# A change to a kernel

A Trainium2 kernel in raw Bass. Each change is traced through the code before it is run; then its result is given, and at the end why.

## The kernel

This version passes the check below. Parts that the changes do not touch are left out, as marked.

~~~python
from contextlib import ExitStack
import concourse.bass as bass
from concourse import mybir
P = 128
F32 = mybir.dt.float32
I32 = mybir.dt.int32
ALU = mybir.AluOpType
ACT = mybir.ActivationFunctionType
AX_X = mybir.AxisListType.X
DVE = mybir.EngineType.DVE
LN_EPS = 1e-5
RING = 16
HALF = RING // 2
FREED = 4
SPAN = 2 * RING
SELS = 8
SUMS = 4
GROUP = 7
ROUTED = 2
class Chain:
    def __init__(self, eng, sem):
        self.eng, self.sem, self.n, self.loop = eng, sem, 0, None
    def value(self):
        if self.loop is None:
            return self.n
        i, start, per = self.loop
        return i * per + self.n
    def __call__(self, ins):
        self.n += 1
        ins.then_inc(self.sem, 1)
        self.eng.wait_ge(self.sem, self.value())
    def enter(self, i, per):
        self.loop = (i, self.n, per)
    def leave(self, passes):
        _, start, per = self.loop
        assert self.n - start == per, (self.n - start, per)
        self.n, self.loop = start + per * passes, None
def gnn_moe(nc, x, src_rows, dst_rows, weight_rows, src_cols, dst_cols, weight_cols, epsilon,
            w1t, w2t, gnn_rows, g1t, beta1t, wr, br, ln_gt, ln_bt, expert_w1, expert_w2,
            expert_bias, consts, out):
    NODES, D = x.shape
    NT = NODES // P
    NG = NT // GROUP
    ET = src_rows.shape[0]
    STEPS = ET + NT - 1
    PASSES = STEPS // RING
    BORDER_PASSES = (NT - 1) // RING
    SPANS = ET // SPAN
    REST_PASSES = (ET - SPANS * SPAN) // RING
    HID = w1t.shape[1]
    DC, HC = D // P, HID // P
    E, _, FF = expert_w1.shape
    FC = FF // P
    SLOT_TILES = (ROUTED * NODES + E * (P - 1)) // P
    BOUND = 512
    assert ET % RING == 0 and (NT - 1) % RING == 0 and NG * GROUP == NT and D == 256 and FF == 1024
    x_scratch = nc.dram_tensor("normed_nodes", (NODES, D), F32, kind="Internal").ap()
    SLOT_W = D + 2
    slot_in = nc.dram_tensor("slot_inputs", (SLOT_TILES * P, SLOT_W), F32, kind="Internal").ap()
    with ExitStack() as ctx:
        def sb(name, shape, dt=F32):
            return ctx.enter_context(nc.sbuf_tensor(name, shape, dt))
        def sem(name):
            return ctx.enter_context(nc.semaphore(name))
        region_a = sb("region_a", [P, E * DC * FF])
        region_b = sb("region_b", [P, E * FC * D])
        agg = sb("agg", [P, NT * D])
        const = sb("const", [P, 4 * P + 2])
        ident, before, iota, ones = (const[:, n * P:(n + 1) * P] for n in range(4))
        bank = [ctx.enter_context(nc.psum_tensor(f"bank{n}", [P, BOUND], F32)) for n in range(8)]
        xn = region_a[:, 0:NT * D]
        used = [0]
        def carve(n, dt=F32):
            at = used[0]
            used[0] += n
            assert used[0] <= E * FC * D
            view = region_b[:, at:at + n]
            return view if dt is F32 else view.bitcast(dt)
# ... lines 79 to 94 left out
        empty_slot = sb("empty_slot", [P, SLOT_W])
        ln_eps = sb("ln_eps", [P, 1])
        COLS = STEPS + RING
        src_sb, lo_sb = carve(COLS, I32), carve(COLS, I32)
        rel_sb, wgt_sb, dstf = carve(COLS), carve(COLS), carve(ET)
        dst_sb = carve(ET, I32)
        gathered = carve(RING * D).rearrange("p (r d) -> p r d", r=RING)
        select = carve(SELS * P).rearrange("p (r d) -> p r d", r=SELS)
        staged = carve(2 * RING, I32)
        border = carve(5 * P)
        border_rows = carve(3 * P)
        border_at = carve(1, I32)
        stats = carve(GROUP * 6)
        moments = carve(GROUP * 2)
        rstd = carve(GROUP)
        at = NT * D
        views = []
        for width in (HID, HID, D, D, D, D, D, D, 6, 2, 1):
# ... lines 113 to 116 left out
        used[0] = 0
        scores, onehot0, onehot1, both, work, running, other = (carve(NT * E) for _ in range(7))
        per_token = [carve(NT) for _ in range(4)]
        ahead = [carve(E) for _ in range(5)]
        ends = carve(P * E)
        expert_f = carve(P)
        row_stage = carve(GROUP * ROUTED * SLOT_W).rearrange("p (k c d) -> p k c d", k=GROUP, c=ROUTED)
        token_ids = carve(NT, I32)
        place_stage = carve(GROUP * ROUTED, I32)
        used_agg = [0]
# ... lines 127 to 134 left out
        bias = carve_agg(2 * (FF + D)).rearrange("p (r d) -> p r d", r=2)
# ... lines 136 to 139 left out
        w2_all = region_b
        s_const = sem("const_loaded")
        s_edges = sem("edges_loaded")
        s_x = sem("x_loaded")
        s_dve = sem("dve_step")
        s_sqrt_in = sem("variance_ready")
        s_sqrt = sem("deviation_ready")
        s_xn = sem("normed_ready")
        s_xn_stored = sem("normed_stored")
        s_dstf = sem("dst_float_ready")
        s_bcast = sem("first_dst_spread")
# ... lines 151 to 155 left out
        s_staged = sem("indices_staged")
        s_gather = [sem(f"gathered{n}") for n in range(RING)]
        s_select = sem("selection_ready")
        s_partial = sem("partial_sum_ready")
        s_added = sem("partial_sum_added")
        s_claimed = sem("slots_claimed")
        s_param = sem("parameters_loaded")
        s_zero = sem("zero_tile_ready")
        s_cleared = sem("slots_cleared")
        s_xg = sem("x_tile_loaded")
        s_x1 = sem("x1_ready")
        s_node = sem("node_layer_step")
        s_x1_stored = sem("x1_stored")
# ... lines 169 to 175 left out
        s_wait = sem("pool_waited")
        s_settle = sem("dve_settled")
        s_weights = sem("expert_weights_loaded")
        s_xin = [sem(f"slot_rows_loaded{r}") for r in range(2)]
        s_bias = [sem(f"bias_loaded{r}") for r in range(2)]
        s_xt, s_xs, s_f1, s_hb, s_ht, s_ge, s_f2, s_ys = (sem(n) for n in (
            "slot_rows_turned", "slot_rows_scaled", "up_ready", "up_biased", "up_turned", "gelu_ready", "down_ready", "down_biased"))
# ... lines 183 to 187 left out
        def group_rows(dram, g):
            return dram[bass.ds(g * (GROUP * P), GROUP * P), :].rearrange("(t p) d -> p t d", p=P)
        def tiled(view):
            return view.rearrange("p (t d) -> p t d", d=D)
        PER_TILE = 13
        LOOKED = 2
        PAIRS = (SLOT_TILES - LOOKED) // 2
        @block.sync
        def _(sp):
            for src, dst in ((dst_cols, dst_sb), (src_cols, src_sb[:, NT - 1:STEPS]), (weight_cols, wgt_sb[:, NT - 1:STEPS])):
                sp.dma_start(dst, src).then_inc(s_edges, 16)
            sp.dma_start(const[:, :], consts).then_inc(s_const, 16)
            sp.dma_start(tiled(xn), x.rearrange("(t p) d -> p t d", p=P)).then_inc(s_x, 16)
            for g in range(NG):
                sp.wait_ge(s_xn, g + 1)
                sp.dma_start(group_rows(x_scratch, g), tiled(xn[:, g * GROUP * D:(g + 1) * GROUP * D])).then_inc(s_xn_stored, 16)
            params = ((w1_sb[:, :].rearrange("p (c n) -> p c n", c=DC), w1t.rearrange("(c p) n -> p c n", p=P)),
                      (w2_sb[:, :].rearrange("p (c n) -> p c n", c=HC), w2t.rearrange("(c p) n -> p c n", p=P)),
# ... lines 206 to 208 left out
                      (eps_col, epsilon.to_broadcast([P, 1])))
            for dst, src in params:
                sp.dma_start(dst, src).then_inc(s_param, 16)
            sp.wait_ge(s_zero, 3)
            sp.dma_start(slot_in.rearrange("(t p) d -> p t d", p=P),
                         empty_slot[:, :].rearrange("p (t d) -> p t d", t=1).to_broadcast([P, SLOT_TILES, SLOT_W])).then_inc(s_cleared, 16)
            sp.dma_start(out[NODES:NODES + P, :], empty_slot[:, 0:D]).then_inc(s_cleared, 16)
            def node_rows(dram, t):
                return dram[bass.ds(t * P, P), :]
            sp.dma_start(x_tile, node_rows(x, 0)).then_inc(s_xg, 16)
            with sp.Fori(0, NT - 1) as t:
                sp.wait_ge(s_x1, t + 1)
                sp.dma_start(node_rows(out, t), x_tile).then_inc(s_x1_stored, 16)
                sp.wait_ge(s_x1_stored, t * 16 + 16)
                sp.wait_ge(s_y, t + 1)
                sp.dma_start(x_tile, node_rows(x, t + 1)).then_inc(s_xg, 16)
            sp.wait_ge(s_x1, NT)
            sp.dma_start(node_rows(out, NT - 1), x_tile).then_inc(s_x1_stored, 16)
            sp.wait_ge(s_routed, 1)
            for e in range(E):
                sp.dma_start(w1_all[:, e * DC * FF:(e + 1) * DC * FF].rearrange("p (c n) -> p c n", c=DC),
                             expert_w1[e].rearrange("(c p) n -> p c n", p=P)).then_inc(s_weights, 16)
            for k in range(GROUP):
                sp.wait_ge(s_sent[k], 16 * ROUTED * NG)
            sp.wait_ge(s_x1_stored, 16 * NT)
            for e in range(E):
                sp.dma_start(w2_all[:, e * FC * D:(e + 1) * FC * D].rearrange("p (c n) -> p c n", c=FC),
                             expert_w2[e].rearrange("(c p) n -> p c n", p=P)).then_inc(s_weights, 16)
            def load_rows(j, r):
                sp.dma_start(x_in[:, r, :], slot_in[bass.ds(j * P, P), 0:D]).then_inc(s_xin[r], 16)
            def load_meta(j, r):
                sp.dma_start(meta[:, r, :], slot_in[bass.ds(j * P, P), D:SLOT_W]).then_inc(s_meta[r], 16)
            def load_bias(j, r):
                e = sp.value_load(tile_expert[0:1, bass.ds(j, 1)], min_val=0, max_val=E - 1)
                sp.dma_start(bias[:, r, :], expert_bias[bass.ds(e, 1), :].to_broadcast([P, FF + D])).then_inc(s_bias[r], 16)
            AHEAD = 2 * LOOKED
            def slot_tile(j, r, m):
                load_more = not isinstance(j, int) or j + AHEAD < SLOT_TILES
                if load_more:
                    sp.wait_ge(s_xt, j + LOOKED + 1)
                    load_rows(j + AHEAD, r)
                more = load_more or j + LOOKED < SLOT_TILES
                if more:
                    sp.wait_ge(s_ys, j + 2)
                    load_bias(j + LOOKED, r)
                sp.wait_ge(s_y_added[r], m * 16 + 16)
                if more:
                    load_meta(j + LOOKED, r)
                    sp.sem_inc(s_y_free, 1)
            for j in range(LOOKED):
                load_rows(j, j)
                load_meta(j, j)
                load_bias(j, j)
            for j in range(LOOKED):
                sp.wait_ge(s_xt, j + 1)
                load_rows(j + LOOKED, j)
            SP_PAIRS = (SLOT_TILES - AHEAD) // 2
# ... lines 266 to 270 left out
            for r in range(2):
                sp.wait_ge(s_y_added[r], 16 * ((SLOT_TILES + 1 - r) // 2))
        @block.scalar
        def _(act):
            for g in range(NG):
                act.wait_ge(s_sqrt_in, g + 1)
                nc.scalar.activation(rstd[:, :], moments[:, 1::2], ACT.Sqrt).then_inc(s_sqrt, 1)
            act.wait_ge(s_param, 160)
            act.wait_ge(s_zero, 2)
            def deviation(t, n):
                act.wait_ge(s_var, t * 4 + n + 1)
                nc.scalar.activation(n_rstd, n_moments[:, 1:2], ACT.Sqrt, bias=ln_eps[:, :]).then_inc(s_dev, 1)
            def node_tile(t):
                act.wait_ge(s_h0t, t + 1)
                nc.scalar.copy(h0t, bank[4][:, 0:D]).then_inc(s_h0c, 1)
                deviation(t, 0)
                act.wait_ge(s_z1t, t + 1)
                for c in range(HC):
                    ins = nc.scalar.activation(act1t[:, c * P:(c + 1) * P], bank[6][:, c * P:(c + 1) * P], ACT.Relu,
                                               bias=beta1_col[:, c:c + 1], scale=g1_col[:, c:c + 1])
                ins.then_inc(s_a1, 1)
                deviation(t, 1)
                deviation(t, 2)
                act.wait_ge(s_yt, t + 1)
                nc.scalar.copy(yt, bank[4][:, 0:D]).then_inc(s_yc, 1)
                deviation(t, 3)
            act.wait_ge(s_plan, 1)
            with act.Fori(0, NT) as t:
                node_tile(t)
            act.wait_ge(s_shift, 1)
            nc.scalar.activation(scores, work, ACT.Exp).then_inc(s_exp, 1)
            def slot_tile(j):
                for half in range(2):
                    act.wait_ge(s_ht, j * 2 + half + 1)
                    nc.scalar.activation(hid_t[:, half * BOUND:(half + 1) * BOUND], bank[half][:, :], ACT.Gelu).then_inc(s_ge, 1)
            with act.Fori(0, PAIRS) as i:
                for r in range(2):
                    slot_tile(i * 2 + r)
            for j in range(2 * PAIRS, SLOT_TILES):
                slot_tile(j)
        @block.gpsimd
        def _(pool):
            nc.gpsimd.memset(empty_slot[:, 0:D + 1], 0.0).then_inc(s_zero, 1)
            nc.gpsimd.memset(ln_eps[:, :], LN_EPS).then_inc(s_zero, 1)
            pool.wait_ge(s_border_at, 1)
            for n, rows in enumerate((src_rows, dst_rows, weight_rows)):
                dst = border_rows[:, n * P:(n + 1) * P]
                pool.indirect_dma_start(dst[0:NT - 1, :] if n == 2 else dst[0:NT - 1, :].bitcast(I32), None, rows,
                                        bass.IndirectOffsetOnAxis(ap=border_at[0:NT - 1, :], axis=0)).then_inc(s_border_rows, 16)
            pool.wait_ge(s_xn_stored, 16 * NG)
            pool.wait_ge(s_plan, 1)
            with pool.Fori(0, PASSES // 2) as pair:
                for half in range(4):
                    i, first = pair * 2 + half // 2, half % 2 * HALF
                    now = staged[:, half * HALF:(half + 1) * HALF]
                    nc.gpsimd.tensor_copy(now, src_sb[:, bass.ds(i * RING + first, HALF)]).then_inc(s_staged, 1)
                    pool.wait_ge(s_staged, pair * 4 + half + 1)
                    for k in range(first, first + HALF):
                        if k % FREED == 0:
                            pool.wait_ge(s_partial, i * RING + k + FREED)
                            pool.sem_inc(s_wait, 1)
                        pool.indirect_dma_start(gathered[:, k, :], None, x_scratch,
                                                bass.IndirectOffsetOnAxis(ap=now[:, k - first:k - first + 1], axis=0)).then_inc(s_gather[k], 16)
            pool.wait_ge(s_cleared, 32)
            with pool.Fori(0, NG) as g:
                for k in range(GROUP):
                    pool.wait_ge(s_row, g * GROUP + k + 1)
                    pool.sem_inc(s_wait, 1)
                    for c in range(ROUTED):
                        at = place_stage[:, c * GROUP + k:c * GROUP + k + 1]
                        pool.indirect_dma_start(slot_in, bass.IndirectOffsetOnAxis(ap=at, axis=0), row_stage[:, k, c, :], None).then_inc(s_sent[k], 16)
            pool.wait_ge(s_x1_stored, 16 * NT)
            def add_outputs(j, r, m_last):
                if m_last is not None:
                    pool.wait_ge(s_y_added[1 - r], m_last * 16 + 16)
                pool.wait_ge(s_yw, j + 1)
                pool.sem_inc(s_wait, 1)
                pool.indirect_dma_start(out, bass.IndirectOffsetOnAxis(ap=meta[:, r, 1:2].bitcast(I32), axis=0), y_sb[:, r, :], None,
                                        compute_op=ALU.add).then_inc(s_y_added[r], 16)
            add_outputs(0, 0, None)
            with pool.Fori(0, (SLOT_TILES - 1) // 2) as i:
                add_outputs(i * 2 + 1, 1, i)
                add_outputs(i * 2 + 2, 0, i)
            if SLOT_TILES % 2 == 0:
                add_outputs(SLOT_TILES - 1, 1, (SLOT_TILES - 1) // 2)
        @block.tensor
        def _(pe):
# ... lines 358 to 360 left out
            CH = ET // 4
# ... lines 362 to 366 left out
            def turn(dst, src, chunks):
                for c in range(chunks):
                    ins = nc.tensor.transpose(dst[:, c * P:(c + 1) * P], src[:, c * P:(c + 1) * P], ident)
                return ins
            def product(dst, left, right, chunks, n):
                for c in range(chunks):
                    ins = nc.tensor.matmul(dst, left[:, c * P:(c + 1) * P], right[:, c * n:(c + 1) * n], start=(c == 0), stop=(c == chunks - 1))
                return ins
            def sum_step(i, k):
                pe.wait_ge(s_select, i * RING + k + 1)
                pe.wait_ge(s_gather[k], i * 16 + 16)
                pe.wait_ge(s_added, i * RING + k + 1)
                nc.tensor.matmul(bank[k % SUMS][:, 0:D], select[:, k % SELS, :], gathered[:, k, :], start=True, stop=True).then_inc(s_partial, 1)
            def node_tile(t):
                yield 4
                pe.wait_ge(s_h0, t + 1)
                turn(bank[4], h0, DC).then_inc(s_h0t, 1)
                for c in range(DC):
                    yield 2 - c
                    if c == 0:
                        pe.wait_ge(s_h0c, t + 1)
                    ins = nc.tensor.matmul(bank[5][:, 0:HID], h0t[:, c * P:(c + 1) * P], w1_sb[:, c * HID:(c + 1) * HID], start=(c == 0), stop=(c == DC - 1))
                ins.then_inc(s_m1, 1)
                yield 5
                pe.wait_ge(s_z1, t + 1)
                turn(bank[6], hidden, HC).then_inc(s_z1t, 1)
                yield 2
                for c in range(HC):
                    yield 1
                    if c == 0:
                        pe.wait_ge(s_a1, t + 1)
                    ins = nc.tensor.matmul(bank[7][:, 0:D], act1t[:, c * P:(c + 1) * P], w2_sb[:, c * D:(c + 1) * D], start=(c == 0), stop=(c == HC - 1))
                ins.then_inc(s_m2, 1)
                yield 9
                pe.wait_ge(s_y, t + 1)
                turn(bank[4], normed, DC).then_inc(s_yt, 1)
                yield 2
                pe.wait_ge(s_yc, t + 1)
                for c in range(DC):
                    ins = nc.tensor.matmul(bank[5][:, 0:E], yt[:, c * P:(c + 1) * P], wr_sb[:, c * E:(c + 1) * E], start=(c == 0), stop=(c == DC - 1))
                ins.then_inc(s_lg, 1)
            pe.wait_ge(s_param, 160)
            with pe.Fori(0, BORDER_PASSES) as i:
                for k in range(RING):
                    sum_step(i, k)
            tiles_done = pe.alloc_register("tiles_done_pe")
            pe.reg_mov(tiles_done, 0)
            with pe.Fori(0, SPANS) as i:
                complete = pe.value_load(lo_sb[0:1, bass.ds(i * SPAN + (NT - 1), 1)], min_val=0, max_val=NT)
# ... lines 416 to 431 left out
            with pe.Fori(PASSES - REST_PASSES, PASSES) as i:
                for k in range(RING):
                    sum_step(i, k)
            with pe.Fori(0, NT):
                with pe.If_lt(tiles_done, NT):
                    for _ in node_tile(pe.snap(tiles_done, min_val=0, max_val=NT - 1)):
                        pass
                    pe.reg_add(tiles_done, tiles_done, 1)
            pe.wait_ge(s_both, 1)
            nc.tensor.matmul(bank[0][:, 0:NT * E], before, both, start=True, stop=True).then_inc(s_count, 1)
            nc.tensor.matmul(bank[1][:, 0:NT * E], ones, both, start=True, stop=True).then_inc(s_count, 1)
            pe.wait_ge(s_weights, 32 * E)
            def turn_rows(j, r, m):
                pe.wait_ge(s_xin[r], m * 16 + 16)
                for c in range(DC):
                    ins = nc.tensor.transpose(bank[4][:, c * P:(c + 1) * P], x_in[:, r, c * P:(c + 1) * P], ident)
                ins.then_inc(s_xt, 1)
            def up(j, r, e):
                pe.wait_ge(s_xs, j + 1)
                for half in range(2):
                    for c in range(DC):
                        w = w1_all[:, bass.ds(e * (DC * FF) + (c * FF + half * BOUND), BOUND)]
                        ins = nc.tensor.matmul(bank[2 + half][:, :], xt[:, r, c * P:(c + 1) * P], w, start=(c == 0), stop=(c == DC - 1))
                    ins.then_inc(s_f1, 1)
            def turn_hidden(j):
                for half in range(2):
                    pe.wait_ge(s_hb, j * 2 + half + 1)
                    for c in range(4):
                        at = half * BOUND + c * P
                        ins = nc.tensor.transpose(bank[half][:, c * P:(c + 1) * P], hid[:, at:at + P], ident)
                    ins.then_inc(s_ht, 1)
# ... lines 463 to 470 left out
            turn_rows(0, 0, 0)
            up(0, 0, e0)
            turn_rows(1, 1, 0)
            def slot_tile(j, r, m, e, e_next):
                turn_hidden(j)
                if e_next is not None:
                    up(j + 1, 1 - r, e_next)
                if m is not None:
                    turn_rows(j + 2, r, m + 1)
                pe.wait_ge(s_ys, j + 1)
                down(j, e)
# ... lines 482 to 489 left out
        def _(dve):
            chain = Chain(dve, s_dve)
            GE = NT * E
            dve.wait_ge(s_edges, 48)
            dve.tensor_copy(dstf, dst_sb).then_inc(s_dstf, 1)
            dve.memset(src_sb[:, STEPS:COLS], 0)
            dve.memset(agg[:, :], 0.0)
            CH = ET // 4
            for n in range(4):
                dve.wait_ge(s_bcast, n + 1)
                chain(dve.tensor_copy(lo_sb[:, NT - 1 + n * CH:NT - 1 + (n + 1) * CH], bank[n][:, 0:CH]))
            chain(dve.tensor_scalar(lo_sb[:, NT - 1:STEPS], lo_sb[:, NT - 1:STEPS], 7, None, ALU.arith_shift_right))
            lo_f = gathered[:, 0:7, :].rearrange("p r d -> p (r d)")[:, 0:ET]
            chain(dve.tensor_copy(lo_f, lo_sb[:, NT - 1:STEPS]))
            chain(dve.scalar_tensor_tensor(out=rel_sb[:, NT - 1:STEPS], in0=lo_f, scalar=-128.0, in1=dstf, op0=ALU.mult, op1=ALU.add))
            junk = gathered[:, 7:14, :].rearrange("p r d -> p (r d)")[0:NT - 1, 0:ET]
            cnt, base, dead = (border[0:NT - 1, 3 * P + n:3 * P + n + 1] for n in range(3))
            dve.wait_ge(s_const, 16)
            dve.tensor_scalar(empty_slot[:, D + 1:D + 2].bitcast(I32), const[:, 4 * P + 1:4 * P + 2], float(NODES), None, ALU.add).then_inc(s_zero, 1)
            border_of = const[0:NT - 1, 4 * P:4 * P + 1]
            chain(dve.tensor_scalar(junk, lo_f[0:NT - 1, :], border_of, None, ALU.is_lt))
            chain(dve.tensor_reduce(cnt, junk, AX_X, ALU.add))
            dve.tensor_scalar(dead, cnt, 0.5, 65536.0, ALU.is_lt, ALU.mult)
            dve.tensor_scalar(border_at[0:NT - 1, :], cnt, -1.0, 0.0, ALU.add, ALU.max).then_inc(s_border_at, 1)
            dve.wait_ge(s_border_rows, 48)
            chain(dve.tensor_scalar(base, border_of, -128.0, None, ALU.mult))
            dve.tensor_copy(border[0:NT - 1, 0:P], border_rows[0:NT - 1, 0:P].bitcast(I32))
            dve.tensor_copy(border[0:NT - 1, 2 * P:3 * P], border_rows[0:NT - 1, 2 * P:3 * P])
            chain(dve.tensor_scalar(base, base, dead, None, ALU.add))
            dve.tensor_scalar(border[0:NT - 1, P:2 * P], border_rows[0:NT - 1, P:2 * P].bitcast(I32), base, None, ALU.add).then_inc(s_border_in, 1)
            dve.wait_ge(s_border_t, 3)
            dve.memset(rel_sb[:, STEPS:COLS], 0.0)
            dve.memset(wgt_sb[:, STEPS:COLS], 0.0)
            dve.tensor_scalar(lo_sb[:, 0:NT - 1], iota[:, 0:NT - 1], 1.0, None, ALU.add)
            dve.tensor_copy(src_sb[:, 0:NT - 1], bank[4][:, 0:NT - 1])
            dve.tensor_copy(rel_sb[:, 0:NT - 1], bank[5][:, 0:NT - 1])
            chain(dve.tensor_copy(wgt_sb[:, 0:NT - 1], bank[6][:, 0:NT - 1]))
            dve.sem_inc(s_added, SUMS)
            dve.wait_ge(s_x, 16)
            for g in range(NG):
                for k in range(GROUP):
                    t = g * GROUP + k
                    ins = dve.bn_stats(stats[:, k * 6:k * 6 + 6], xn[:, t * D:(t + 1) * D])
                chain(ins)
                for k in range(GROUP):
                    ins = dve.bn_aggr(moments[:, 2 * k:2 * k + 2], stats[:, k * 6:k * 6 + 6])
                chain(ins)
                dve.tensor_scalar(moments[:, 1::2], moments[:, 1::2], LN_EPS, None, ALU.add).then_inc(s_sqrt_in, 1)
                dve.wait_ge(s_sqrt, g + 1)
                chain(dve.reciprocal(rstd[:, :], rstd[:, :]))
                for k in range(GROUP):
                    t = g * GROUP + k
                    ins = dve.tensor_scalar(xn[:, t * D:(t + 1) * D], xn[:, t * D:(t + 1) * D], moments[:, 2 * k:2 * k + 1],
                                            rstd[:, k:k + 1], ALU.subtract, ALU.mult)
                ins.then_inc(s_xn, 1)
            dve.sem_inc(s_plan, 1)
            def build_select(n, k):
                dve.tensor_scalar(select[:, k % SELS, :], iota, rel_sb[:, bass.ds(n, 1)], wgt_sb[:, bass.ds(n, 1)],
                                  ALU.is_equal, ALU.mult).then_inc(s_select, 1)
            for n in range(SELS - 1):
                build_select(n, n)
            def sum_step(i, k, tile):
                dve.wait_ge(s_partial, i * RING + k + RING)
                build_select(i * RING + k + SELS - 1, k + SELS - 1)
                dve.wait_ge(s_added, i * RING + k + SUMS)
                dve.wait_ge(s_partial, i * RING + k + RING + 1)
                rows = agg[:, bass.ds(tile * D, D)]
                dve.tensor_tensor(rows, rows, bank[k % SUMS][:, 0:D], ALU.add).then_inc(s_added, 1)
            def node_tile(t):
                own = Chain(dve, s_node)
                own.enter(t, PER_TILE)
                def moments_of(view):
                    own(dve.bn_stats(n_stats, view))
                    dve.sem_inc(s_settle, 1)
                    dve.bn_aggr(n_moments, n_stats).then_inc(s_var, 1)
                def normalise(dst, src, n):
                    dve.wait_ge(s_dev, t * 4 + n + 1)
                    own(dve.reciprocal(n_rstd, n_rstd))
                    return dve.tensor_scalar(dst, src, n_moments[:, 0:1], n_rstd, ALU.subtract, ALU.mult)
                yield 1
                cols = bass.ds(t * D, D)
                dve.scalar_tensor_tensor(out=h0, in0=xn[:, cols], scalar=eps_col, in1=agg[:, cols], op0=ALU.mult, op1=ALU.add).then_inc(s_h0, 1)
                yield 5
                dve.wait_ge(s_m1, t + 1)
                own(dve.tensor_tensor(hidden, bank[5][:, 0:HID], b1_row, ALU.add))
                yield 1
                moments_of(hidden)
                yield 2
                normalise(hidden, hidden, 0).then_inc(s_z1, 1)
                yield 8
                dve.wait_ge(s_m2, t + 1)
                own(dve.tensor_tensor(second, bank[7][:, 0:D], b2_row, ALU.add))
                moments_of(second)
                yield 2
                own(normalise(second, second, 1))
                own(dve.tensor_tensor(second, second, g2_row, ALU.mult))
                yield 1
                own(dve.tensor_tensor(second, second, beta2_row, ALU.add))
                dve.wait_ge(s_xg, t * 16 + 16)
                dve.scalar_tensor_tensor(out=x_tile, in0=second, scalar=0.0, in1=x_tile, op0=ALU.max, op1=ALU.add).then_inc(s_x1, 1)
                yield 1
                dve.wait_ge(s_x1, t + 1)
                moments_of(x_tile)
                yield 2
                normalise(normed, x_tile, 2).then_inc(s_y, 1)
                yield 1
                dve.wait_ge(s_y, t + 1)
                moments_of(normed)
                yield 2
                normalise(agg[:, cols], normed, 3)
                yield 2
                dve.wait_ge(s_lg, t + 1)
                dve.tensor_tensor(logits[:, bass.ds(t * E, E)], bank[5][:, 0:E], br_row, ALU.add).then_inc(s_lt, 1)
                assert own.n == PER_TILE, own.n
            def tiles_of(i):
                return nc.values_load_multi_w_load_instructions(
                    lo_sb[0:1, bass.ds(i * RING, RING)], engines=[DVE], min_val=0, max_val=NT - 1,
                    skip_runtime_bounds_check_because="node numbers are below the padded count")[1]
            dve.wait_ge(s_param, 160)
            with dve.Fori(0, BORDER_PASSES) as i:
                tiles = tiles_of(i)
                for k in range(RING):
                    sum_step(i, k, tiles[k])
            tiles_done = dve.alloc_register("tiles_done_dve")
            dve.reg_mov(tiles_done, 0)
            with dve.Fori(0, SPANS) as i:
                tiles = first_tiles = tiles_of(i * 2 + BORDER_PASSES)
# ... lines 617 to 637 left out
            with dve.Fori(PASSES - REST_PASSES, PASSES) as i:
                tiles = tiles_of(i)
                for k in range(RING):
                    sum_step(i, k, tiles[k])
            dve.wait_ge(s_added, SUMS + STEPS)
            with dve.Fori(0, NT):
                with dve.If_lt(tiles_done, NT):
                    for _ in node_tile(dve.snap(tiles_done, min_val=0, max_val=NT - 1)):
                        pass
                    dve.reg_add(tiles_done, tiles_done, 1)
            dve.wait_ge(s_lt, NT)
            def te(view):
                return view.rearrange("p (t e) -> p t e", e=E)
            def over_experts(per_tok):
                return per_tok.rearrange("p (t e) -> p t e", e=1).to_broadcast([P, NT, E])
            def over_tokens(per_e):
                return per_e.rearrange("p (t e) -> p t e", t=1).to_broadcast([P, NT, E])
# ... lines 655 to 715 left out
            def stage_rows(g, first):
                for k in range(GROUP):
                    if not first:
                        dve.wait_ge(s_sent[k], g * (16 * ROUTED))
                    dve.tensor_copy(place_stage.rearrange("p (c k) -> p c k", c=ROUTED)[:, :, k:k + 1],
                                    place[:, :].rearrange("p (c t) -> p c t", c=ROUTED)[:, :, bass.ds(g * GROUP + k, 1)])
                    dve.tensor_copy(row_stage[:, k, :, D:D + 1], share[:, :].rearrange("p (c t) -> p c t", c=ROUTED)[:, :, bass.ds(g * GROUP + k, 1)])
                    for c in range(ROUTED):
                        dve.tensor_copy(row_stage[:, k, c, D + 1:D + 2].bitcast(I32), token_ids[:, bass.ds(g * GROUP + k, 1)])
                        ins = dve.tensor_copy(row_stage[:, k, c, 0:D], agg[:, bass.ds((g * GROUP + k) * D, D)])
                    ins.then_inc(s_row, 1)
            stage_rows(0, True)
            with dve.Fori(1, NG) as g:
                stage_rows(g, False)
            dve.wait_ge(s_weights, 32 * E)
            def scale_rows(j, r, e):
                dve.wait_ge(s_xt, j + 1)
                for c in range(DC):
                    at = bass.ds(e * DC + c, 1)
                    ins = dve.tensor_scalar(xt[:, r, c * P:(c + 1) * P], bank[4][:, c * P:(c + 1) * P], ln_g_col[:, at], ln_b_col[:, at], ALU.mult, ALU.add)
                ins.then_inc(s_xs, 1)
# ... lines 737 to 755 left out
            def slot_tile(j, r, m, m_next, e_after):
                if m_next is not None:
                    add_bias(j + 1, 1 - r, m_next)
                if e_after is not None:
                    scale_rows(j + 2, r, e_after)
                take_output(j, r, m)
# ... lines 762 to 768 left out
def kernel(**inputs):
# ... lines 770 to 773 left out
    N, D = inp["x"].shape
# ... lines 775 to 779 left out
    def rows(a, fill):
        b = np.full((tiles * P,), fill, a.dtype)
        b[:edges] = a
        return b.reshape(tiles, P)
    src, dst, wgt = rows(inp["src"], 0), rows(inp["dst"], nodes - 1), rows(inp["edge_weight"], 0)
    k = np.arange(P, dtype=np.float32)
    consts = np.concatenate([np.eye(P), k[:, None] < k[None, :], np.tile(k, (P, 1)), np.ones((P, P)), k[:, None] + 1, k[:, None]], axis=1).astype(np.float32)
    def tcol(a, w):
        return np.ascontiguousarray(a.reshape(-1, P).T)
# ... lines 789 to 803 left out
    args = [nc.dram_tensor(n, a.shape, mybir.dt.from_np(a.dtype), kind="ExternalInput").ap() for n, a in arrays.items()]
    out = nc.dram_tensor("out", (nodes + P, D), F32, kind="ExternalOutput").ap()
# ... lines 806 to 809 left out
~~~

## The check

Each version is built for the chip and then run in the instruction-level simulator with its race detector on. The run must end, and the outputs must be finite and agree with the reference within bounds. A version can fail by a data race, a semaphore race, a deadlock, NaN or inf, wrong values, a read of memory that it has not written, or a refusal by the build. The simulator fills memory that was never written with NaN and refuses most reads of bytes that still belong to an earlier tile. The race detector takes semaphore waits and drains, with what follows from them, as order. Queue order serves between TensorE's matmuls and transposes, except in the row-tile case below; on another engine it does not order a compute instruction's write after an earlier compute instruction's read, whatever the distance. It also counts as data races, when nothing orders them, two engines on one PSUM bank and 32-partition quadrant, reads included; two matmuls from different row tiles of one tiling mode into one bank and quadrant; and two Pool instructions in which different Q7 cores both read or both write the same 16 partitions, the cores being counted from each operand's start partition. A wait on an engine's compute instruction covers its earlier compute instructions. Most reads of SBUF or PSUM bytes last written under another tensor's name are refused, padding included.

## Change 1, to the kernel above

~~~diff
--- before.py
+++ after.py
@@ -10,7 +10,6 @@
 DVE = mybir.EngineType.DVE
 LN_EPS = 1e-5
 RING = 16
-HALF = RING // 2
 FREED = 4
 SPAN = 2 * RING
 SELS = 8
@@ -46,14 +45,17 @@
     PASSES = STEPS // RING
     BORDER_PASSES = (NT - 1) // RING
     SPANS = ET // SPAN
+    CLEARED = 7
+    LATE = 2
     REST_PASSES = (ET - SPANS * SPAN) // RING
+    TAIL_TILES = 3
     HID = w1t.shape[1]
     DC, HC = D // P, HID // P
     E, _, FF = expert_w1.shape
     FC = FF // P
     SLOT_TILES = (ROUTED * NODES + E * (P - 1)) // P
     BOUND = 512
-    assert ET % RING == 0 and (NT - 1) % RING == 0 and NG * GROUP == NT and D == 256 and FF == 1024
+    assert ET % RING == 0 and STEPS % (2 * SPAN) == 0 and (NT - 1) % RING == 0 and NG * GROUP == NT and SLOT_TILES % CLEARED == 0 and D == 256 and FF == 1024
     x_scratch = nc.dram_tensor("normed_nodes", (NODES, D), F32, kind="Internal").ap()
     SLOT_W = D + 2
     slot_in = nc.dram_tensor("slot_inputs", (SLOT_TILES * P, SLOT_W), F32, kind="Internal").ap()
@@ -100,13 +102,13 @@
         dst_sb = carve(ET, I32)
         gathered = carve(RING * D).rearrange("p (r d) -> p r d", r=RING)
         select = carve(SELS * P).rearrange("p (r d) -> p r d", r=SELS)
-        staged = carve(2 * RING, I32)
+        staged = carve(2 * SPAN, I32)
         border = carve(5 * P)
         border_rows = carve(3 * P)
         border_at = carve(1, I32)
         stats = carve(GROUP * 6)
         moments = carve(GROUP * 2)
-        rstd = carve(GROUP)
+        rstd, shift = carve(NT), carve(NT)
         at = NT * D
         views = []
         for width in (HID, HID, D, D, D, D, D, D, 6, 2, 1):
@@ -120,6 +122,7 @@
         ahead = [carve(E) for _ in range(5)]
         ends = carve(P * E)
         expert_f = carve(P)
+        used[0] = (E - LATE) * FC * D
         row_stage = carve(GROUP * ROUTED * SLOT_W).rearrange("p (k c d) -> p k c d", k=GROUP, c=ROUTED)
         token_ids = carve(NT, I32)
         place_stage = carve(GROUP * ROUTED, I32)
@@ -140,10 +143,13 @@
         w2_all = region_b
         s_const = sem("const_loaded")
         s_edges = sem("edges_loaded")
-        s_x = sem("x_loaded")
+        s_x = [sem(f"x_loaded{g}") for g in range(NG)]
+        s_dst = sem("destinations_loaded")
+        s_agg_clear = sem("sums_cleared")
         s_dve = sem("dve_step")
         s_sqrt_in = sem("variance_ready")
         s_sqrt = sem("deviation_ready")
+        s_scaling = sem("scale_and_shift_ready")
         s_xn = sem("normed_ready")
         s_xn_stored = sem("normed_stored")
         s_dstf = sem("dst_float_ready")
@@ -160,7 +166,8 @@
         s_added = sem("partial_sum_added")
         s_claimed = sem("slots_claimed")
         s_param = sem("parameters_loaded")
-        s_zero = sem("zero_tile_ready")
+        s_zero = sem("empty_slot_ready")
+        s_eps = sem("ln_eps_ready")
         s_cleared = sem("slots_cleared")
         s_xg = sem("x_tile_loaded")
         s_x1 = sem("x1_ready")
@@ -176,6 +183,7 @@
         s_wait = sem("pool_waited")
         s_settle = sem("dve_settled")
         s_weights = sem("expert_weights_loaded")
+        s_late_weights = sem("last_expert_weights_loaded")
         s_xin = [sem(f"slot_rows_loaded{r}") for r in range(2)]
         s_bias = [sem(f"bias_loaded{r}") for r in range(2)]
         s_xt, s_xs, s_f1, s_hb, s_ht, s_ge, s_f2, s_ys = (sem(n) for n in (
@@ -194,10 +202,16 @@
         PAIRS = (SLOT_TILES - LOOKED) // 2
         @block.sync
         def _(sp):
-            for src, dst in ((dst_cols, dst_sb), (src_cols, src_sb[:, NT - 1:STEPS]), (weight_cols, wgt_sb[:, NT - 1:STEPS])):
-                sp.dma_start(dst, src).then_inc(s_edges, 16)
+            def load_x(g):
+                sp.dma_start(tiled(xn[:, g * GROUP * D:(g + 1) * GROUP * D]), group_rows(x, g)).then_inc(s_x[g], 16)
+            load_x(0)
+            sp.dma_start(dst_sb, dst_cols).then_inc(s_dst, 16)
             sp.dma_start(const[:, :], consts).then_inc(s_const, 16)
-            sp.dma_start(tiled(xn), x.rearrange("(t p) d -> p t d", p=P)).then_inc(s_x, 16)
+            load_x(1)
+            for dst, src in ((src_sb, src_cols), (wgt_sb, weight_cols)):
+                sp.dma_start(dst[:, NT - 1:STEPS], src).then_inc(s_edges, 16)
+            for g in range(2, NG):
+                load_x(g)
             for g in range(NG):
                 sp.wait_ge(s_xn, g + 1)
                 sp.dma_start(group_rows(x_scratch, g), tiled(xn[:, g * GROUP * D:(g + 1) * GROUP * D])).then_inc(s_xn_stored, 16)
@@ -209,10 +223,12 @@
                       (eps_col, epsilon.to_broadcast([P, 1])))
             for dst, src in params:
                 sp.dma_start(dst, src).then_inc(s_param, 16)
-            sp.wait_ge(s_zero, 3)
-            sp.dma_start(slot_in.rearrange("(t p) d -> p t d", p=P),
-                         empty_slot[:, :].rearrange("p (t d) -> p t d", t=1).to_broadcast([P, SLOT_TILES, SLOT_W])).then_inc(s_cleared, 16)
+            sp.wait_ge(s_zero, 2)
             sp.dma_start(out[NODES:NODES + P, :], empty_slot[:, 0:D]).then_inc(s_cleared, 16)
+            with sp.Fori(0, SLOT_TILES // CLEARED) as n:
+                sp.wait_ge(s_cleared, n * 16 + 16)
+                sp.dma_start(slot_in[bass.ds(n * (CLEARED * P), CLEARED * P), :].rearrange("(t p) d -> p t d", p=P),
+                             empty_slot[:, :].rearrange("p (t d) -> p t d", t=1).to_broadcast([P, CLEARED, SLOT_W])).then_inc(s_cleared, 16)
             def node_rows(dram, t):
                 return dram[bass.ds(t * P, P), :]
             sp.dma_start(x_tile, node_rows(x, 0)).then_inc(s_xg, 16)
@@ -225,15 +241,17 @@
             sp.wait_ge(s_x1, NT)
             sp.dma_start(node_rows(out, NT - 1), x_tile).then_inc(s_x1_stored, 16)
             sp.wait_ge(s_routed, 1)
+            sp.wait_ge(s_x1_stored, 16 * NT)
             for e in range(E):
                 sp.dma_start(w1_all[:, e * DC * FF:(e + 1) * DC * FF].rearrange("p (c n) -> p c n", c=DC),
                              expert_w1[e].rearrange("(c p) n -> p c n", p=P)).then_inc(s_weights, 16)
+            def load_w2(e, sem):
+                sp.dma_start(w2_all[:, e * FC * D:(e + 1) * FC * D].rearrange("p (c n) -> p c n", c=FC),
+                             expert_w2[e].rearrange("(c p) n -> p c n", p=P)).then_inc(sem, 16)
+            for e in range(E - LATE):
+                load_w2(e, s_weights)
             for k in range(GROUP):
                 sp.wait_ge(s_sent[k], 16 * ROUTED * NG)
-            sp.wait_ge(s_x1_stored, 16 * NT)
-            for e in range(E):
-                sp.dma_start(w2_all[:, e * FC * D:(e + 1) * FC * D].rearrange("p (c n) -> p c n", c=FC),
-                             expert_w2[e].rearrange("(c p) n -> p c n", p=P)).then_inc(s_weights, 16)
             def load_rows(j, r):
                 sp.dma_start(x_in[:, r, :], slot_in[bass.ds(j * P, P), 0:D]).then_inc(s_xin[r], 16)
             def load_meta(j, r):
@@ -259,6 +277,8 @@
                 load_rows(j, j)
                 load_meta(j, j)
                 load_bias(j, j)
+            for e in range(E - LATE, E):
+                load_w2(e, s_late_weights)
             for j in range(LOOKED):
                 sp.wait_ge(s_xt, j + 1)
                 load_rows(j + LOOKED, j)
@@ -272,11 +292,17 @@
                 sp.wait_ge(s_y_added[r], 16 * ((SLOT_TILES + 1 - r) // 2))
         @block.scalar
         def _(act):
+            act.wait_ge(s_eps, 1)
             for g in range(NG):
+                of_group = slice(g * GROUP, (g + 1) * GROUP)
                 act.wait_ge(s_sqrt_in, g + 1)
-                nc.scalar.activation(rstd[:, :], moments[:, 1::2], ACT.Sqrt).then_inc(s_sqrt, 1)
+                nc.scalar.activation(rstd[:, of_group], moments[:, 1::2], ACT.Sqrt, bias=ln_eps[:, :]).then_inc(s_sqrt, 1)
+                act.wait_ge(s_scaling, g + 1)
+                for t in range(g * GROUP, (g + 1) * GROUP):
+                    rows = xn[:, t * D:(t + 1) * D]
+                    ins = nc.scalar.activation(rows, rows, ACT.Identity, bias=shift[:, t:t + 1], scale=rstd[:, t:t + 1])
+                ins.then_inc(s_xn, 1)
             act.wait_ge(s_param, 160)
-            act.wait_ge(s_zero, 2)
             def deviation(t, n):
                 act.wait_ge(s_var, t * 4 + n + 1)
                 nc.scalar.activation(n_rstd, n_moments[:, 1:2], ACT.Sqrt, bias=ln_eps[:, :]).then_inc(s_dev, 1)
@@ -311,7 +337,8 @@
         @block.gpsimd
         def _(pool):
             nc.gpsimd.memset(empty_slot[:, 0:D + 1], 0.0).then_inc(s_zero, 1)
-            nc.gpsimd.memset(ln_eps[:, :], LN_EPS).then_inc(s_zero, 1)
+            nc.gpsimd.memset(ln_eps[:, :], LN_EPS).then_inc(s_eps, 1)
+            nc.gpsimd.memset(agg[:, :], 0.0).then_inc(s_agg_clear, 1)
             pool.wait_ge(s_border_at, 1)
             for n, rows in enumerate((src_rows, dst_rows, weight_rows)):
                 dst = border_rows[:, n * P:(n + 1) * P]
@@ -319,19 +346,18 @@
                                         bass.IndirectOffsetOnAxis(ap=border_at[0:NT - 1, :], axis=0)).then_inc(s_border_rows, 16)
             pool.wait_ge(s_xn_stored, 16 * NG)
             pool.wait_ge(s_plan, 1)
-            with pool.Fori(0, PASSES // 2) as pair:
-                for half in range(4):
-                    i, first = pair * 2 + half // 2, half % 2 * HALF
-                    now = staged[:, half * HALF:(half + 1) * HALF]
-                    nc.gpsimd.tensor_copy(now, src_sb[:, bass.ds(i * RING + first, HALF)]).then_inc(s_staged, 1)
-                    pool.wait_ge(s_staged, pair * 4 + half + 1)
-                    for k in range(first, first + HALF):
-                        if k % FREED == 0:
-                            pool.wait_ge(s_partial, i * RING + k + FREED)
+            with pool.Fori(0, STEPS // (2 * SPAN)) as i:
+                for half in range(2):
+                    now = staged[:, half * SPAN:(half + 1) * SPAN]
+                    nc.gpsimd.tensor_copy(now, src_sb[:, bass.ds(i * (2 * SPAN) + half * SPAN, SPAN)]).then_inc(s_staged, 1)
+                    pool.wait_ge(s_staged, i * 2 + half + 1)
+                    for n in range(SPAN):
+                        if n % FREED == 0:
+                            pool.wait_ge(s_partial, i * (2 * SPAN) + (half * SPAN + n + FREED))
                             pool.sem_inc(s_wait, 1)
-                        pool.indirect_dma_start(gathered[:, k, :], None, x_scratch,
-                                                bass.IndirectOffsetOnAxis(ap=now[:, k - first:k - first + 1], axis=0)).then_inc(s_gather[k], 16)
-            pool.wait_ge(s_cleared, 32)
+                        pool.indirect_dma_start(gathered[:, n % RING, :], None, x_scratch,
+                                                bass.IndirectOffsetOnAxis(ap=now[:, n:n + 1], axis=0)).then_inc(s_gather[n % RING], 16)
+            pool.wait_ge(s_cleared, 16 * (1 + SLOT_TILES // CLEARED))
             with pool.Fori(0, NG) as g:
                 for k in range(GROUP):
                     pool.wait_ge(s_row, g * GROUP + k + 1)
@@ -405,10 +431,10 @@
                 for c in range(DC):
                     ins = nc.tensor.matmul(bank[5][:, 0:E], yt[:, c * P:(c + 1) * P], wr_sb[:, c * E:(c + 1) * E], start=(c == 0), stop=(c == DC - 1))
                 ins.then_inc(s_lg, 1)
-            pe.wait_ge(s_param, 160)
             with pe.Fori(0, BORDER_PASSES) as i:
                 for k in range(RING):
                     sum_step(i, k)
+            pe.wait_ge(s_param, 160)
             tiles_done = pe.alloc_register("tiles_done_pe")
             pe.reg_mov(tiles_done, 0)
             with pe.Fori(0, SPANS) as i:
@@ -432,15 +458,19 @@
             with pe.Fori(PASSES - REST_PASSES, PASSES) as i:
                 for k in range(RING):
                     sum_step(i, k)
-            with pe.Fori(0, NT):
-                with pe.If_lt(tiles_done, NT):
-                    for _ in node_tile(pe.snap(tiles_done, min_val=0, max_val=NT - 1)):
-                        pass
-                    pe.reg_add(tiles_done, tiles_done, 1)
+            def rest_of_tiles(first, end):
+                with pe.Fori(first, end):
+                    with pe.If_lt(tiles_done, NT):
+                        for _ in node_tile(pe.snap(tiles_done, min_val=0, max_val=NT - 1)):
+                            pass
+                        pe.reg_add(tiles_done, tiles_done, 1)
+            rest_of_tiles(0, TAIL_TILES)
+            with pe.If_lt(tiles_done, NT):
+                rest_of_tiles(TAIL_TILES, NT)
             pe.wait_ge(s_both, 1)
             nc.tensor.matmul(bank[0][:, 0:NT * E], before, both, start=True, stop=True).then_inc(s_count, 1)
             nc.tensor.matmul(bank[1][:, 0:NT * E], ones, both, start=True, stop=True).then_inc(s_count, 1)
-            pe.wait_ge(s_weights, 32 * E)
+            pe.wait_ge(s_weights, 16 * (2 * E - LATE))
             def turn_rows(j, r, m):
                 pe.wait_ge(s_xin[r], m * 16 + 16)
                 for c in range(DC):
@@ -471,6 +501,7 @@
             turn_rows(0, 0, 0)
             up(0, 0, e0)
             turn_rows(1, 1, 0)
+            pe.wait_ge(s_late_weights, 16 * LATE)
             def slot_tile(j, r, m, e, e_next):
                 turn_hidden(j)
                 if e_next is not None:
@@ -490,18 +521,37 @@
         def _(dve):
             chain = Chain(dve, s_dve)
             GE = NT * E
-            dve.wait_ge(s_edges, 48)
+            def norm_group(g):
+                dve.wait_ge(s_x[g], 16)
+                for k in range(GROUP):
+                    t = g * GROUP + k
+                    ins = dve.bn_stats(stats[:, k * 6:k * 6 + 6], xn[:, t * D:(t + 1) * D])
+                chain(ins)
+                for k in range(GROUP):
+                    ins = dve.bn_aggr(moments[:, 2 * k:2 * k + 2], stats[:, k * 6:k * 6 + 6])
+                ins.then_inc(s_sqrt_in, 1)
+            def scale_and_shift(g):
+                of_group = slice(g * GROUP, (g + 1) * GROUP)
+                dve.wait_ge(s_sqrt, g + 1)
+                chain(dve.reciprocal(rstd[:, of_group], rstd[:, of_group]))
+                dve.scalar_tensor_tensor(out=shift[:, of_group], in0=moments[:, 0::2], scalar=-1.0, in1=rstd[:, of_group],
+                                         op0=ALU.mult, op1=ALU.mult).then_inc(s_scaling, 1)
+            norm_group(0)
+            dve.wait_ge(s_dst, 16)
             dve.tensor_copy(dstf, dst_sb).then_inc(s_dstf, 1)
+            scale_and_shift(0)
+            norm_group(1)
             dve.memset(src_sb[:, STEPS:COLS], 0)
-            dve.memset(agg[:, :], 0.0)
+            scale_and_shift(1)
             CH = ET // 4
             for n in range(4):
                 dve.wait_ge(s_bcast, n + 1)
-                chain(dve.tensor_copy(lo_sb[:, NT - 1 + n * CH:NT - 1 + (n + 1) * CH], bank[n][:, 0:CH]))
+                ins = dve.tensor_copy(lo_sb[:, NT - 1 + n * CH:NT - 1 + (n + 1) * CH], bank[n][:, 0:CH])
+            chain(ins)
             chain(dve.tensor_scalar(lo_sb[:, NT - 1:STEPS], lo_sb[:, NT - 1:STEPS], 7, None, ALU.arith_shift_right))
             lo_f = gathered[:, 0:7, :].rearrange("p r d -> p (r d)")[:, 0:ET]
             chain(dve.tensor_copy(lo_f, lo_sb[:, NT - 1:STEPS]))
-            chain(dve.scalar_tensor_tensor(out=rel_sb[:, NT - 1:STEPS], in0=lo_f, scalar=-128.0, in1=dstf, op0=ALU.mult, op1=ALU.add))
+            dve.scalar_tensor_tensor(out=rel_sb[:, NT - 1:STEPS], in0=lo_f, scalar=-128.0, in1=dstf, op0=ALU.mult, op1=ALU.add)
             junk = gathered[:, 7:14, :].rearrange("p r d -> p (r d)")[0:NT - 1, 0:ET]
             cnt, base, dead = (border[0:NT - 1, 3 * P + n:3 * P + n + 1] for n in range(3))
             dve.wait_ge(s_const, 16)
@@ -511,13 +561,20 @@
             chain(dve.tensor_reduce(cnt, junk, AX_X, ALU.add))
             dve.tensor_scalar(dead, cnt, 0.5, 65536.0, ALU.is_lt, ALU.mult)
             dve.tensor_scalar(border_at[0:NT - 1, :], cnt, -1.0, 0.0, ALU.add, ALU.max).then_inc(s_border_at, 1)
+            for g in (2, 3):
+                norm_group(g)
+                scale_and_shift(g)
             dve.wait_ge(s_border_rows, 48)
             chain(dve.tensor_scalar(base, border_of, -128.0, None, ALU.mult))
             dve.tensor_copy(border[0:NT - 1, 0:P], border_rows[0:NT - 1, 0:P].bitcast(I32))
             dve.tensor_copy(border[0:NT - 1, 2 * P:3 * P], border_rows[0:NT - 1, 2 * P:3 * P])
             chain(dve.tensor_scalar(base, base, dead, None, ALU.add))
             dve.tensor_scalar(border[0:NT - 1, P:2 * P], border_rows[0:NT - 1, P:2 * P].bitcast(I32), base, None, ALU.add).then_inc(s_border_in, 1)
+            for g in (4, 5, 6):
+                norm_group(g)
+                scale_and_shift(g)
             dve.wait_ge(s_border_t, 3)
+            dve.wait_ge(s_edges, 32)
             dve.memset(rel_sb[:, STEPS:COLS], 0.0)
             dve.memset(wgt_sb[:, STEPS:COLS], 0.0)
             dve.tensor_scalar(lo_sb[:, 0:NT - 1], iota[:, 0:NT - 1], 1.0, None, ALU.add)
@@ -525,24 +582,8 @@
             dve.tensor_copy(rel_sb[:, 0:NT - 1], bank[5][:, 0:NT - 1])
             chain(dve.tensor_copy(wgt_sb[:, 0:NT - 1], bank[6][:, 0:NT - 1]))
             dve.sem_inc(s_added, SUMS)
-            dve.wait_ge(s_x, 16)
-            for g in range(NG):
-                for k in range(GROUP):
-                    t = g * GROUP + k
-                    ins = dve.bn_stats(stats[:, k * 6:k * 6 + 6], xn[:, t * D:(t + 1) * D])
-                chain(ins)
-                for k in range(GROUP):
-                    ins = dve.bn_aggr(moments[:, 2 * k:2 * k + 2], stats[:, k * 6:k * 6 + 6])
-                chain(ins)
-                dve.tensor_scalar(moments[:, 1::2], moments[:, 1::2], LN_EPS, None, ALU.add).then_inc(s_sqrt_in, 1)
-                dve.wait_ge(s_sqrt, g + 1)
-                chain(dve.reciprocal(rstd[:, :], rstd[:, :]))
-                for k in range(GROUP):
-                    t = g * GROUP + k
-                    ins = dve.tensor_scalar(xn[:, t * D:(t + 1) * D], xn[:, t * D:(t + 1) * D], moments[:, 2 * k:2 * k + 1],
-                                            rstd[:, k:k + 1], ALU.subtract, ALU.mult)
-                ins.then_inc(s_xn, 1)
             dve.sem_inc(s_plan, 1)
+            dve.wait_ge(s_agg_clear, 1)
             def build_select(n, k):
                 dve.tensor_scalar(select[:, k % SELS, :], iota, rel_sb[:, bass.ds(n, 1)], wgt_sb[:, bass.ds(n, 1)],
                                   ALU.is_equal, ALU.mult).then_inc(s_select, 1)
@@ -605,11 +646,11 @@
                 return nc.values_load_multi_w_load_instructions(
                     lo_sb[0:1, bass.ds(i * RING, RING)], engines=[DVE], min_val=0, max_val=NT - 1,
                     skip_runtime_bounds_check_because="node numbers are below the padded count")[1]
-            dve.wait_ge(s_param, 160)
             with dve.Fori(0, BORDER_PASSES) as i:
                 tiles = tiles_of(i)
                 for k in range(RING):
                     sum_step(i, k, tiles[k])
+            dve.wait_ge(s_param, 160)
             tiles_done = dve.alloc_register("tiles_done_dve")
             dve.reg_mov(tiles_done, 0)
             with dve.Fori(0, SPANS) as i:
@@ -640,11 +681,15 @@
                 for k in range(RING):
                     sum_step(i, k, tiles[k])
             dve.wait_ge(s_added, SUMS + STEPS)
-            with dve.Fori(0, NT):
-                with dve.If_lt(tiles_done, NT):
-                    for _ in node_tile(dve.snap(tiles_done, min_val=0, max_val=NT - 1)):
-                        pass
-                    dve.reg_add(tiles_done, tiles_done, 1)
+            def rest_of_tiles(first, end):
+                with dve.Fori(first, end):
+                    with dve.If_lt(tiles_done, NT):
+                        for _ in node_tile(dve.snap(tiles_done, min_val=0, max_val=NT - 1)):
+                            pass
+                        dve.reg_add(tiles_done, tiles_done, 1)
+            rest_of_tiles(0, TAIL_TILES)
+            with dve.If_lt(tiles_done, NT):
+                rest_of_tiles(TAIL_TILES, NT)
             dve.wait_ge(s_lt, NT)
             def te(view):
                 return view.rearrange("p (t e) -> p t e", e=E)
@@ -727,7 +772,6 @@
             stage_rows(0, True)
             with dve.Fori(1, NG) as g:
                 stage_rows(g, False)
-            dve.wait_ge(s_weights, 32 * E)
             def scale_rows(j, r, e):
                 dve.wait_ge(s_xt, j + 1)
                 for c in range(DC):
~~~

### Trace

1. The hunks in order:
- Constants: `HALF` is removed; `CLEARED`, `LATE`, `TAIL_TILES` and asserts are added.
- Carving: `staged` grows to 64 columns; `rstd` and `shift` are NT wide; `row_stage`, `token_ids`, `place_stage` move to `(E - LATE) * FC * D` in `region_b`.
- Semaphores: `s_x[g]`, `s_dst`, `s_agg_clear`, `s_scaling`, `s_eps`, `s_late_weights`.
- SP: x is loaded per group, slots are cleared in a loop, w2 loads early except for two experts.
- ACT: Sqrt takes an epsilon bias; Identity normalises `xn` in place.
- Pool: clears `agg`; gathers in spans of 32; has a new clear count.
- PE and DVE: `s_param` waits move, the tail is split, weight waits change, DVE normalisation is spread out.

2. Shapes. DVE handles groups 0, 1, (2, 3), (4, 5, 6), so NG=7, NT=49 and 48 border steps fit. E comes from the inputs; for E=8, SLOT_TILES = (12544+1016)//128 = 105 = 7·15. Then `region_b` has 16384 columns and the moved carve starts at 12288: 3612+49+14 gives 15963, which fits. Lines 127 to 134 are left out. ET is not printed, so the phase-one total cannot be formed; its growth is 32 + 91 columns, under 0.5 KiB per partition.

3. Initial loads. `load_x(g)` has its own semaphore, and DVE waits `s_x[g]` at 16. `s_dst` covers `dst_sb`. `s_edges` gets two increments of 16, and DVE waits for 32 before `s_plan`. The DMA writes columns 48 to STEPS; DVE's memsets start at STEPS and the border copies end at 48. They are disjoint. The DVE memset of `src_sb` before the edges arrive therefore races with nothing.

4. Does group g+1 overwrite `stats` or `moments` too soon? `bn_aggr` of group 0 increments `s_sqrt_in`; ACT waits 1 and increments `s_sqrt`; DVE waits 1. So the next `bn_stats` follows that read of `stats`. `shift` reads `moments[:, 0::2]` without a DVE wait of its own, but `chain(ins)` after the next group's last `bn_stats` waits on a later DVE instruction, which covers it before `bn_aggr` writes. ACT's read of `moments[:, 1::2]` is behind `s_sqrt`. The same holds for groups 3 and 6. Closed.

5. ACT normalisation. `rstd` is written by Sqrt, inverted in place after `s_sqrt` and chained; `shift = -mean * rstd` increments `s_scaling`. Identity computes `x*rstd - mean*rstd`, which equals the old subtract-multiply. Its operands are fp32 SBUF columns, which the Trainium skill gives as ACTIVATE's `func(scale * in + bias)` with per-partition scale and bias. The DVE reads of `xn` precede `s_scaling`. `ln_eps` is waited for through `s_eps`.

6. DVE now reads `xn` in `h0`, and ACT wrote it. Is there an order? ACT's `s_xn` is waited by SP, whose store increments `s_xn_stored`; Pool waits `16 * NG`; gathers increment `s_gather`; PE waits and increments `s_partial`; DVE waits on that in `sum_step`. So all seven groups precede the first `h0`.

7. `agg` clear. Pool writes it once and increments `s_agg_clear`; DVE waits 1 before the first add. The Pool memsets all start at partition 0, so each core keeps its own partitions.

8. Dropped chains. The four `lo_sb` copies go to different columns, and `chain(ins)` on the last covers all before the shift. `rel_sb`'s write and read of `lo_f` are covered by the chains after `junk` and the reduce; its first reader, `build_select`, is much later. `dead` is covered by the chain on `base`.

9. Gather loop. `sum_step` on DVE waits `n + 17` for step n, so `s_partial` starts 16 ahead (its initial increment is in lines left out). At n=0 Pool wants 4, at n=16 it wants 20, that is steps 0 to 3 done, the four ring slots about to be rewritten. At the second trip's first half, base 64, the preceding waits reached 64, so steps 0 to 47 are done; `staged[0:32]` served steps 0 to 31. Closed, also on the last trip, since STEPS is a multiple of 64. `s_staged` goes 1, 2, then 3, 4, matching `i * 2 + half + 1`. Slot `n % RING` matches PE's k.

10. Slot clearing. `s_zero` reaches 2 through the Pool memset and DVE's column. The `out` clear gives 16; trip n waits `16n+16`, with one DMA outstanding. For 15 trips the end is 256, and Pool waits 16·16=256. No partial count is ambiguous. DVE's increment needs only const, destinations and groups 0 and 1, and the SP queue issued those loads earlier: no cycle.

11. `s_param` moves past border sums, which read only `select`, `gathered` and `agg`. Parameters are first used in `node_tile`, after the new waits. SP reaches the parameter loads after seven `s_xn`, none of which needs parameters.

12. Tail. PE and DVE each run at most 3 guarded tiles, then up to 46 inside an outer test. Starting from 0 done, 3+46=49; from 48, one; from 49, none. ACT and SP still expect 49 in total. Waits use the tile number, so both stay in step.

13. Early w2. Columns 0 to 12287 now load before scatters finish. Who still reads there? `row_stage`, `token_ids` and `place_stage` have moved above. `place` and `share` are declared in lines left out. `scores`, `both`, `ends` and others must be finished at `s_routed`, whose increment is also left out (655 to 715). No printed line after that block touches the low scratch. `tile_expert` must already lie outside `region_b`, since the slot loop read it after all w2 loads in the passing code.

14. Late w2 covers columns from 12288. SP waits every `s_sent[k]` first, so the scatter reads are complete. PE waits `16*(2E-2)` on `s_weights` for all w1 and early w2, then `16 * LATE` before the first `slot_tile`, which holds `down`. Both `turn_rows` calls come before that wait and the late loads need no `s_xt`, so there is no cycle.

15. DVE drops its `s_weights` wait. `scale_rows` still waits `s_xt`, which PE gives after its weight wait and `s_xin`; the latter follows `s_sent`, hence `s_row`. Old `agg` reads are ordered. `add_bias` is partly left out; its input comes from PE's `up`.

16. Weighing: no printed line shows a fault. The riskiest new access is the early w2 DMA over routing scratch, closed by `sp.wait_ge(s_routed, 1)` together with the moved carve, as far as printed; the unseen increment is the residual doubt. Next is the cross-engine `xn` read, closed by the `s_xn_stored` chain. The forecast is a pass.

Verdict before the run: it passes the check (chance of passing: 80 in 100).

### Result

The version passed the check.

## Why change 1 passed

A near version deadlocked:

~~~text
DeadlockException: Deadlock detected!
simulate(): machine quiescent with 23 timeline(s) still parked — deadlock:
  core 0 I-2303: parked on SemWait { wait: SyncWait { sync_type: semaphore, id: 113, ant_name: Some("deviation_ready"), wait_mode: sem_ge_imm, wait_value: Some(1), wait_reg: None }, receive_overhead_ns: 7 }
  core 0 I-362: parked on SemWait { wait: SyncWait { sync_type: semaphore, id: 146, ant_name: Some("zero_tile_ready"), wait_mode: sem_ge_imm, wait_value: Some(3), wait_reg: None }, receive_overhead_ns: 4 }
[cut]
~~~

From that version to this one:

~~~diff
--- before.py
+++ after.py
@@ -167,5 +167,6 @@
         s_claimed = sem("slots_claimed")
         s_param = sem("parameters_loaded")
-        s_zero = sem("zero_tile_ready")
+        s_zero = sem("empty_slot_ready")
+        s_eps = sem("ln_eps_ready")
         s_cleared = sem("slots_cleared")
         s_xg = sem("x_tile_loaded")
@@ -223,5 +224,5 @@
             for dst, src in params:
                 sp.dma_start(dst, src).then_inc(s_param, 16)
-            sp.wait_ge(s_zero, 3)
+            sp.wait_ge(s_zero, 2)
             sp.dma_start(out[NODES:NODES + P, :], empty_slot[:, 0:D]).then_inc(s_cleared, 16)
             with sp.Fori(0, SLOT_TILES // CLEARED) as n:
@@ -292,5 +293,5 @@
         @block.scalar
         def _(act):
-            act.wait_ge(s_zero, 3)
+            act.wait_ge(s_eps, 1)
             for g in range(NG):
                 of_group = slice(g * GROUP, (g + 1) * GROUP)
@@ -337,5 +338,5 @@
         def _(pool):
             nc.gpsimd.memset(empty_slot[:, 0:D + 1], 0.0).then_inc(s_zero, 1)
-            nc.gpsimd.memset(ln_eps[:, :], LN_EPS).then_inc(s_zero, 1)
+            nc.gpsimd.memset(ln_eps[:, :], LN_EPS).then_inc(s_eps, 1)
             nc.gpsimd.memset(agg[:, :], 0.0).then_inc(s_agg_clear, 1)
             pool.wait_ge(s_border_at, 1)
~~~

The change moves DVE's first two normalisation groups, and with them ACT's first two Sqrts, in front of DVE's write to `empty_slot`, and gives the Sqrt `bias=ln_eps[:, :]`, so ACT must wait for that constant first. The near version broke here.

DVE's contribution to `s_zero` is the `tensor_scalar(empty_slot[:, D + 1:D + 2]...)`. In program order it follows `scale_and_shift(0)` and `scale_and_shift(1)`, which wait `s_sqrt` at 1 and 2, and only ACT increments that.

In the near version ACT began with `act.wait_ge(s_zero, 3)`. Pool's two memsets give 2; the third increment is DVE's, behind `dve.wait_ge(s_sqrt, g + 1)`. ACT waited for DVE and DVE for ACT. The message shows both sides: I-2303 parked on `deviation_ready` at 1, the name of `s_sqrt`, and I-362 on `zero_tile_ready` at 3. I-362 is likely ACT's wait, since SP's wait at 3 stands behind seven `s_xn` that ACT never gave.

`act.wait_ge(s_eps, 1)` breaks the cycle. Pool's `ln_eps` memset alone feeds it, with no Pool wait before it. SP's threshold falls to 2 to match. The deciding rule comes from the code: each engine runs its stream in order, so a wait must not need an increment queued behind its own result.

On a chip. No chip run of this version is shown, and a pass in the simulator leaves that open.

The trace in hindsight. The forecast was right. Step 5 names the deciding line, "`ln_eps` is waited for through `s_eps`", but does not ask whether that wait closes a cycle with DVE.

Step 10 is false in "DVE's increment needs only const, destinations and groups 0 and 1": it also stands behind `s_sqrt` at 1 and 2 from ACT, and `s_bcast` up to 4. Its "no cycle" holds, because ACT no longer waits on `s_zero`.

Step 11 is false in "read only `select`, `gathered` and `agg`": on DVE the border sums also read the PSUM banks, `iota`, `rel_sb`, `wgt_sb` and `lo_sb`. None of these is loaded under `s_param`, so its conclusion holds.

Step 16 ranks the early w2 load riskiest and does not mention this wait.

Steps 2, 9 and 13 rest on left-out lines or assumed values: E=8, the initial `s_partial` increment, and the places of `place`, `share` and `tile_expert`. The pass settles those doubts for the simulator only.

To carry over. When a change makes an engine wait earlier on a shared counting semaphore, list every increment the threshold needs and check that none is queued behind a wait on output that the same engine gives only after its own wait.
